# A change to a kernel

A Trainium2 kernel in raw Bass. Each change is traced through the code before it is run; then its result is given, and at the end why.

## The inputs

From the reference program:

~~~python
kernel_name = 'mk_gnn_ffn_d2_gnn_r16_b7a4e7'
~~~

The reference program's inputs, by name, type and shape:

~~~text
x: float32 [6250, 256]
src: int32 [100000]
dst: int32 [100000]
edge_attr_64: float32 [100000, 64]
L0_gnn_W_fc: float32 [256, 256]
L0_gnn_W_e: float32 [64, 256]
L0_gnn_attn_h: float32 [8, 32]
L0_gnn_attn_e: float32 [8, 32]
L0_gnn_attn_t: float32 [8, 32]
L0_gnn_bias: float32 [8, 32]
L0_ffn_sW1: float32 [256, 256]
L0_ffn_sb1: float32 [256]
L0_ffn_sW2: float32 [256, 128]
L0_ffn_sb2: float32 [128]
L0_ffn_sW3: float32 [128, 256]
L0_ffn_sb3: float32 [256]
L0_ffn_eW1: float32 [4, 256, 128]
L0_ffn_eb1: float32 [4, 128]
L0_ffn_eW2: float32 [4, 128, 64]
L0_ffn_eb2: float32 [4, 64]
L0_ffn_eW3: float32 [4, 64, 256]
L0_ffn_eb3: float32 [4, 256]
L0_ffn_gW: float32 [256, 4]
L0_ffn_gb: float32 [4]
L1_gnn_W_src: float32 [256, 256]
L1_gnn_gamma: float32 [256]
L1_gnn_beta: float32 [256]
L1_ffn_router_w: float32 [32, 256]
L1_ffn_router_b: float32 [32]
L1_ffn_W1: float32 [32, 256, 64]
L1_ffn_b1: float32 [32, 64]
L1_ffn_W2: float32 [32, 64, 256]
L1_ffn_b2: float32 [32, 256]
~~~

## The kernel

This version passes the check below. Parts that the changes do not touch are left out, as marked.

~~~python
from contextlib import ExitStack, contextmanager
import concourse.bass as bass
from concourse import mybir
fp32 = mybir.dt.float32
bf16 = mybir.dt.bfloat16
i32 = mybir.dt.int32
u32 = mybir.dt.uint32
ALU = mybir.AluOpType
ACT = mybir.ActivationFunctionType
AX = mybir.AxisListType
P = 125
N, E, D = 6250, 100000, 256
NT = N // P
EP = 128
ES = 784
# ... lines 16 to 18 left out
KD = D // 128
H0, HD = 8, 32
DE = 64
NG, SH1, SH2, EH1, EH2 = 4, 256, 128, 128, 64
NE, EH = 32, 64
HB = NE * EH // 128
NR = N + 2 + EP
RB = (N + 127) // 128
QB = 112
UT = 16
# ... lines 29 to 32 left out
LOW = -1.0e30
SKIP = 4000000
GT = 2
GC = GT * P
WROW = 32
# ... lines 38 to 41 left out
GF = 4
# ... lines 43 to 75 left out
def program(nc, x, src, dst, edge_attr, W_fc, W_e, attn_h, attn_e, attn_t, bias, sW1, sb1, sW2, sb2, sW3, sb3,
            eW1, eb1, eW2, eb2, eW3, eb3, gW, gb, W_src, gamma, beta, router_w, router_b, W1, b1, W2, b2, out):
# ... lines 78 to 90 left out
    with ctx:
# ... lines 92 to 96 left out
        def sem(name):
            current[-1][1].append(current[-1][0].enter_context(nc.semaphore(name)))
            return current[-1][1][-1]
        def gather_sem(name):
            return ctx.enter_context(nc.semaphore(name))
# ... lines 102 to 114 left out
        sem.gather = lambda name, n=1: [gather_sem(f"{name}{k}") for k in range(n)]
        pace = {e: ctx.enter_context(nc.semaphore(f"pace_{e}")) for e in ("pe", "act", "dve", "pool", "sp")}
        MEAN = sb(ctx, "MEAN", [P, NT])
        RSTD = sb(ctx, "RSTD", [P, NT])
        ST = sb(ctx, "ST", [P, NT * 6])
        ident = sb(ctx, "ident", [128, 128])
        iota = sb(ctx, "iota", [128, 128])
# ... lines 122 to 136 left out
        with ExitStack() as early:
# ... lines 138 to 141 left out
            with phase():
                constants(nc, sem, ident, iota, below, ones, epsc, FIRSTI, RANKI)
                front(nc, sb, ps, sem, sems, x, src, dst, edge_attr, W_fc, attn_h, attn_t, W_e, attn_e, GX, a_in, ident,
                      iota, below, epsc, FT, ETD, STARTD, PRED, CONTD, CONTP, RANKD, MEAN, RSTD, ST, RDEG, FIRSTI, RANKI,
                      SRCT, RELT, GOES, BASEI, CONTU, WHOLE, RSUMD, GE)
            F = ffn_buffers(sb, early)
            with phase(), ExitStack() as s:
                ACC = sb(s, "ACC0", [128, KD * NR])
                attend(nc, sb, ps, sem, sems, pace, FT, PRED, CONTU, WHOLE, GX, a_in, ident, iota, SRCT, RELT, GOES, BASEI, ACC,
                       F, ffn_weights(F, sW1, sb1, sW2, sb2, sW3, sb3, eW1, eb1, eW2, eb2, eW3, eb3, gW, gb), GE,
                       (x, X, xm_in, bias, F["BI"], bi_in))
                rank_rows(nc, sb, ps, sem, sems, pace, "a", ident, None, ACC, RSUMD)
            with phase():
                gated_experts(nc, sb, ps, sem, sems, RSUMD, RANKI, XND, F, xm_in, bi_in, X, ST, MEAN, RSTD, ident, ones, epsc,
                              SORTD)
        with phase(), ExitStack() as s:
            ACC = sb(s, "ACC1", [128, KD * NR])
            sum_segments(nc, sb, ps, sem, sems, pace, "b", XND, iota, SRCT, RELT, BASEI, ACC)
            rank_rows(nc, sb, ps, sem, sems, pace, "b", ident, W_src, ACC, RSUMD)
# ... lines 161 to 167 left out
        with phase():
            put = mean_route(nc, sb, ps, sem, sems, RSUMD, RANKI, RDEG, gamma, beta, W1, W2, b2, Z, M1, M2, X, ST, MEAN, RSTD,
                             ident, iota, below, epsc, router_w, router_b, PAY, POSI, TE1, TE2, SORTD)
            expert_tiles(nc, sb, ps, sem, sems, SORTD, put, TE1, TE2, M1, b1, M2, ident, out)
def constants(nc, sem, ident, iota, below, ones, epsc, FIRSTI, RANKI):
    set0 = sem("const_set")
    with nc.Block() as block:
        @block.gpsimd
        def _(pool):
# ... lines 177 to 182 left out
            nc.gpsimd.iota(iota[:, :], pattern=[[1, 128]], base=0, channel_multiplier=0,
# ... lines 184 to 189 left out
def norm_stats(nc, sb, sem, tag, X, ST, MEAN, RSTD, epsc, rows=False):
# ... lines 191 to 214 left out
def front(nc, sb, ps, sem, sems, x, src, dst, edge_attr, W_fc, attn_h, attn_t, W_e, attn_e, GX, a_in, ident, iota, below,
# ... lines 216 to 227 left out
    with ExitStack() as s:
# ... lines 229 to 238 left out
        F = sb(s, "F", [EP, ES * H0])
# ... lines 240 to 244 left out
        FB = F[:, :].bitcast(bf16)
# ... lines 246 to 307 left out
        with nc.Block() as block:
            @block.sync
            def _(sp):
                dv = dst[0:EF * ES].rearrange("(p j) -> p j", j=ES)
                dl = dst[EF * ES:E].rearrange("(o j) -> o j", o=1)
                NB = E // (QB * EP)
                QL = E // EP - NB * QB
                sv = src[NB * QB * EP:(NB * QB + QL) * EP].rearrange("(q p) -> q p", p=EP)
                sl = src[(NB * QB + QL) * EP:E].rearrange("(o p) -> o p", o=1)
# ... lines 317 to 336 left out
                sp.dma_start(AH[:, :], attn_h.rearrange("h d -> (h d)").partition_broadcast(128)).then_inc(w_in, 16)
                sp.dma_start(AT[:, :], attn_t.rearrange("h d -> (h d)").partition_broadcast(128)).then_inc(w_in, 16)
# ... lines 339 to 348 left out
                sp.dma_start(AE[:, :], attn_e.rearrange("h d -> (h d)").partition_broadcast(128)).then_inc(we_in, 16)
                sp.dma_start(QI[:, 0:NB, :], src[0:NB * QB * EP].rearrange("(b q p) -> q b p", q=QB, p=EP)).then_inc(q_in, 16)
                sp.dma_start(QI[0:QL, NB, :], sv).then_inc(q_in, 16)
                sp.dma_start(QI[QL:QL + 1, NB, 0:E % EP], sl).then_inc(q_in, 16)
# ... lines 353 to 390 left out
                sp.dma_start(CONTU[:, 0:NCH * EP], CONTP.unsqueeze(0).to_broadcast([H0, UT, NCH * EP])).then_inc(cu_in, 16)
# ... lines 392 to 394 left out
                sp.dma_start(F[:, :], STARTD.rearrange("(p j) h -> p (j h)", j=ES)).then_inc(f_in, 16)
# ... lines 396 to 404 left out
            def _(pool):
# ... lines 406 to 419 left out
                for t in range(GF * UT):
# ... lines 421 to 516 left out
            def _(act):
                def copy_edges(c):
                    if c >= 2:
                        act.wait_ge(sc_ready, c - 1)
                    for h in range(2):
                        act.wait_ge(e_T[h], c + 1)
                        w = C // 4 * EP
                        nc.scalar.activation(eT[c % 2][:, h * w:(h + 1) * w], pE[h][:, 0:w], ACT.Copy).then_inc(e_copied[h], 1)
                def keep(c):
# ... lines 526 to 528 left out
                    nc.scalar.activation(V[:, c * C * H0:(c + 1) * C * H0], pS[:, 0:C * H0], ACT.Copy).then_inc(v_ready, 1)
# ... lines 530 to 533 left out
                def copy_turned(g):
# ... lines 535 to 537 left out
                    nc.scalar.activation(xnT[g % 2][:, :], pT[:, 0:GT * KD * P], ACT.Copy).then_inc(xT_ready, 1)
                def rows(g):
# ... lines 540 to 544 left out
                    for m in range(GT):
                        i = g * GT + m
                        nc.scalar.activation(row[g % 2][:, m, :], pF[m][0:P, 0:D + H0], ACT.Copy)
                        last = nc.scalar.activation(ETS[0:P, i * H0:(i + 1) * H0], pF[m][0:P, D + H0:WX], ACT.Copy)
# ... lines 549 to 566 left out
            def _(dve):
# ... lines 568 to 579 left out
                def onehots(c):
                    if c >= HS:
                        dve.wait_ge(hot_used, c - HS + 1)
                    for to, a, w in ((hotA, DA, P), (hotB, DB, NT)):
                        last = nc.vector.tensor_tensor(to[c % HS], iota[:, 0:w].unsqueeze(1).to_broadcast([EP, C, w]),
                                                       a[:, c * C:(c + 1) * C].unsqueeze(2).to_broadcast([EP, C, w]),
# ... lines 586 to 686 left out
                nc.vector.tensor_tensor_scan(RK[:, :], ONE[:, 0:1].to_broadcast([EP, ES]), RK[:, :], 0.0, ALU.mult, ALU.add)
# ... lines 688 to 709 left out
                def head(h):
                    return F[:, :].rearrange("p (j h) -> p j h", h=H0)[:, :, h]
# ... lines 712 to 716 left out
                for h in range(NPT):
                    dve.wait_ge(v_ready, (h + 1) * (NCH // NPT))
                    a = slice(h * HF * H0, (h + 1) * HF * H0)
                    nc.vector.tensor_tensor(V[:, a], V[:, a], F[:, a], ALU.add).then_inc(parts_ready, 1)
def attend(nc, sb, ps, sem, sems, pace, FT, PRED, CONTU, WHOLE, GX, g_in, ident, iota, SRCT, RELT, GOES, BASEI, ACC,
           FFN, weights, GE, more):
# ... lines 723 to 725 left out
    with ExitStack() as s:
# ... lines 727 to 738 left out
        for n, o in (("f", 0), ("fs", EP), ("top", 3 * EP - 1), ("tot", 4 * EP - 1)):
            U[n] = UB[:, o:o + EP]
        PEN = UB[:, 5 * EP - 1:6 * EP]
        ENDS = UB[:, EP - 1:5 * EP:EP]
        WPEN = sb(s, "WPEN", [128, NCH])
        HSEL = sb(s, "HSEL", [128, H0])
        MSEL = sb(s, "MSEL", [128, UT])
        HSELT = sb(s, "HSELT", [H0, 128])
        FSEL = sb(s, "FSEL", [H0, KD, 128])
        Q = sb(s, "Qends", [128, 7, UT])
        QS = sb(s, "QS", [H0, 7 * UT])
        MR = sb(s, "MR", [H0, UT + 1])
        TR = sb(s, "TR", [H0, UT + 1])
        XA = sb(s, "XA", [H0, 3, UT])
        R = {n: sb(s, f"R_{n}", [H0, UT]) for n in ("pc", "mn", "d0", "d1", "ta", "tw", "tn", "sb", "sn", "be", "aw", "an")}
        FL = sb(s, "FL", [128, KD, 2 * HT + SL * UT])
        def first_at(h):
            return h * HT
        def carry_at(k, h):
            return 2 * HT + k * UT + h * HT
        VAL = [sb(s, f"VAL{h}", [128, KD, HT]) for h in range(2)]
        FT1 = [sb(s, f"FT1{h}", [128, KD, HT]) for h in range(2)]
        BU = sb(s, "BU", [128, UT])
        BU1 = sb(s, "BU1", [128, 1])
        WP = sb(s, "WP", [H0, UT + 1])
        AL = [sb(s, f"AL{k}", [128, 2, KD, UT]) for k in range(SL)]
        pU = ps(s, "pU", [128, 512])
        pQ = ps(s, "apQ", [128, 512])
        pV = ps(s, "apV", [128, 512])
        pL = ps(s, "apL", [128, 512])
        NBK = 4
        pA = [ps(s, f"apA{m}", [128, 512]) for m in range(NBK)]
        MQ, SQ, FQ, GQ, CQ, PQ, WQ = range(7)
# ... lines 772 to 778 stand in the diff
        bu_ready = sem("own_shares")
        a_ready, at_ready = sem("attn_U"), sem("attn_T")
        hot, hot_free, w_ready = sem("ahot"), sem("ahot_free"), sem("aweighted")
        fc_ready, val_ready = sems("firsts_ready", 2), sems("firsts_done", 2)
        prod, pfree = sems("aprod", NBK), sems("abank_free", NBK)
        fw_in, fw_set, fw_pad = sem("ffn_w_in"), sem("ffn_w_set"), sem("ffn_w_pad")
        CPB = UT // NBK
        WB = 4
        WG = UT // WB
        def slots_of(k, i):
            return (k + 1) % SL, i + (k + 1) // SL
        with nc.Block() as block:
            @block.gpsimd
            def _(pool):
                for one in (HSEL, HSELT):
                    nc.gpsimd.memset(one[:, :], 1.0).then_inc(sel, 1)
                nc.gpsimd.memset(FSEL[:, :, :], 1.0).then_inc(sel, 1)
                pool.wait_ge(sel, 3)
                n = 3
                for one, pat, base, mul in ((HSEL, [[-UT, H0]], 0, 1), (HSEL, [[UT, H0]], UT - 1, -1),
                                            (HSELT, [[1, 128]], 0, -UT), (HSELT, [[-1, 128]], UT - 1, UT)):
                    nc.gpsimd.affine_select(out=one[:, :], in_=one[:, :], compare_op=ALU.is_ge, fill=0.0,
                                            base=base, pattern=pat, channel_multiplier=mul).then_inc(sel, 1)
                    n += 1
                    pool.wait_ge(sel, n)
                for sign, base in ((1, 0), (-1, HD - 1)):
                    nc.gpsimd.affine_select(out=FSEL[:, :, :], in_=FSEL[:, :, :], compare_op=ALU.is_ge, fill=0.0, base=base,
                                            pattern=[[128 * sign, KD], [sign, 128]], channel_multiplier=-HD * sign).then_inc(sel, 1)
                    n += 1
                    pool.wait_ge(sel, n)
                nc.gpsimd.iota(BU[:, :], pattern=[[-1, UT]], base=0, channel_multiplier=1,
# ... lines 810 to 822 stand in the diff
                                                pattern=[[128, SEL.shape[1]], [1, 128]], channel_multiplier=-EH2).then_inc(fw_pad, 1)
                        pool.wait_ge(fw_pad, 2)
                        nc.gpsimd.affine_select(out=SEL[:, :, :], in_=SEL[:, :, :], compare_op=ALU.is_ge, fill=0.0, base=EH2 - 1,
                                                pattern=[[-128, SEL.shape[1]], [-1, 128]], channel_multiplier=EH2)
                    if m % WB == 0 and c >= GS:
                        pool.wait_ge(prod[NBK - 1], (c - GS) * CPB + m // NBK + 1)
                    pool.indirect_dma_start(G[c % GS][:, m, :], None, FT[:, :],
                                            bass.IndirectOffsetOnAxis(ap=SRCT[:, t:t + 1], axis=0)
                                            ).then_inc(g_in[c % GS], 16)
            @block.sync
            def _(sp):
                pv = PRED.rearrange("(t p) h -> p t h", p=EP)
                def load(c, k, i, more=True):
                    sp.wait_ge(pre_free, c + 1)
# ... lines 837 to 842 stand in the diff
                xv = x.rearrange("(p i) d -> p (i d)", i=NT)
                sp.dma_start(BI[:, :], bias.rearrange("h d -> (h d)").partition_broadcast(P)).then_inc(bi_in, 16)
                for n, (i0, i1) in enumerate(XPARTS):
                    used = max(c for c in range(NCH) if c % GS < SL and c % GS * UT * RW < i1 * D)
                    sp.wait_ge(prod[NBK - 1], (used + 1) * CPB)
                    for one in PARTS:
                        sp.dma_start(X[one, i0 * D:i1 * D], xv[one, i0 * D:i1 * D]).then_inc(xm_in[n], 16)
                sp.wait_ge(fw_in, 16 * len(weights))
            @block.scalar
            def _(act):
                regs = [[act.alloc_register(f"abase{h}_{m}") for m in range(HT)] for h in range(2)]
                acc = ACC[:, :].rearrange("p (c r) -> p c r", c=KD)
                def penalties(c):
                    nc.scalar.activation(CT[:, :], CONTU[:, ds(c * EP, EP + 1)], ACT.Copy)
                    nc.scalar.activation(PEN[:, :], CONTU[:, ds(c * EP, EP + 1)], ACT.Identity, bias=LOWC[:, :],
                                         scale=-LOW).then_inc(pen_ready, 1)
                def exponentials(c):
                    act.wait_ge(v_ready, c + 1)
                    nc.scalar.activation(U["ex"][:, :], U["less"][:, :], ACT.Exp).then_inc(x_ready, 1)
# ... lines 862 to 871 stand in the diff
                    for j in range(HT):
                        r = act.snap(regs[h][j], min_val=0, max_val=N + 1)
# ... lines 874 to 881 stand in the diff
                            m = h * HT + j
                            if more and m in steps:
                                steps[m](c + 1)
                            b = m % NBK
                            act.wait_ge(prod[b], c * CPB + m // NBK + 1)
                            r = act.snap(regs[h][j], min_val=0, max_val=N + 1)
                            sums = pA[b][:, 0:KD * HW].rearrange("p (c r) -> p c r", c=KD)
                            f = first_at(h) + j
                            n = carry_at(k, h) + j + 1 if m < UT - 1 else carry_at((k + 1) % SL, 0)
                            act.drain()
                            nc.scalar.activation(acc[:, :, ds(r + 1, EP - 1)], sums[:, :, 1:EP], ACT.Copy)
                            nc.scalar.activation(FL[:, :, f:n + 1:n - f], sums[:, :, 0:HW:EP], ACT.Copy).then_inc(pfree[b], 1)
                        act.wait_ge(pfree[NBK - 1], c * CPB + (h + 1) * (CPB // 2) + 1)
                        act.sem_inc(fc_ready[h], 1)
                        if h == 0:
                            finish(1, c + 1)
                    if not (isinstance(c, int) and c + 2 >= NCH):
                        penalties(c + 2)
                    finish(0, c + 1)
                act.load(regs[1], BASEI[0:1, 0:HT])
                act.wait_ge(set_ready, 1)
                unrolled(NCH, SL, first, rest)
                finish(1, NCH + 1)
            @block.tensor
            def _(pe):
                pe.sem_inc(hot_free, 2)
                for b in range(NBK):
                    pe.sem_inc(pfree[b], 1)
                def scores(c):
                    pe.wait_ge(e_ready, c + 1)
                    nc.tensor.transpose(pU[:, 0:EP], SC[:, :, :].rearrange("p h m -> p (h m)"),
                                        ident[0:EP, 0:EP]).then_inc(u_ready, 1)
                def ends(c):
# ... lines 915 to 929 left out
                def first(c, k, i):
                    scores(c)
                    pe.wait_ge(sel2, 1)
                    for step in (ends, own_shares, attention, shares_before):
                        step(c)
# ... lines 935 to 955 left out
            def _(dve):
# ... lines 957 to 966 left out
                nc.vector.tensor_copy(pL[0:EP, 256:256 + EP], iota[0:EP, 0:EP])
# ... lines 968 to 974 left out
                def scores(c, k, i):
# ... lines 976 to 979 left out
                    dve.sem_inc(pre_free, 1)
                    nc.vector.scalar_tensor_tensor(SC[:, :, :], SC[:, :, :], SLOPE, SC[:, :, :], ALU.mult,
                                                   ALU.max).then_inc(e_ready, 1)
                def onehots(c, k, h):
# ... lines 984 to 986 left out
                    nc.vector.tensor_tensor(HOT[c % 2][:, h * HT:(h + 1) * HT, 0:EP],
                                            pL[0:EP, 256:256 + EP].unsqueeze(1).to_broadcast([EP, HT, EP]),
                                            RELT[:, ds(c * UT + h * HT, HT)].unsqueeze(2).to_broadcast([EP, HT, EP]),
# ... lines 990 to 1000 left out
                def sums(c):
# ... lines 1002 to 1009 left out
                    nc.vector.tensor_tensor(Q[:, 0:5, :], pL[:, 400:400 + UT].unsqueeze(1).to_broadcast([128, 5, UT]),
                                            ENDS.unsqueeze(2).to_broadcast([128, 5, UT]), ALU.mult).then_inc(q_ready, 1)
# ... lines 1012 to 1062 left out
                def weight(c, k, n):
# ... lines 1064 to 1067 left out
                    nc.vector.tensor_tensor(v, v, pV[0:EP, 0:128].rearrange("p (h m) -> p h m", m=UT)[:, :, m:m + WB].rearrange("p h m -> p m h").unsqueeze(3)
                                            .to_broadcast([EP, WB, H0, HD]), ALU.mult).then_inc(w_ready, 1)
# ... lines 1070 to 1118 left out
def sum_segments(nc, sb, ps, sem, sems, pace, tag, TABLE, iota, SRCT, RELT, BASEI, ACC):
# ... lines 1120 to 1122 left out
    with ExitStack() as s:
# ... lines 1124 to 1141 left out
        with nc.Block() as block:
# ... lines 1143 to 1170 left out
            def _(act):
                def group(r, g, k):
                    k2 = k % 2
                    nc.scalar.activation(NREL[k2][:, :], RELT[:, ds(g * K, K)], ACT.Copy, scale=-1.0)
                    act.drain()
                    for m in range(K):
                        nc.scalar.activation(OFF[k2][:, m, :], iota[0:EP, 0:EP], ACT.Abs, bias=NREL[k2][:, m:m + 1])
                    act.drain()
                    act.wait_ge(prod[last_bank(k)], r * 2 + k // 2 + 1)
                    nc.scalar.activation(HOT[k2][:, :, :], OFF[k2][:, :, :], ACT.Relu, bias=1.0,
                                         scale=-1.0).then_inc(hot[k2], 1)
                groups(act, group)
            @block.vector
            def _(dve):
                nc.vector.memset(ACC[:, :], 0.0)
                dve.drain()
                regs = [dve.alloc_register(f"base_{tag}{m}") for m in range(K)]
                acc = ACC[:, :].rearrange("p (c r) -> p c r", c=KD)
# ... lines 1189 to 1202 left out
def rank_rows(nc, sb, ps, sem, sems, pace, tag, ident, weight, ACC, RSUMD):
    K = 7
    with ExitStack() as s:
# ... lines 1206 to 1212 left out
        with nc.Block() as block:
            @block.scalar
            def _(act):
                v = ACC[:, :].rearrange("p (c r) -> p c r", c=KD)
                for k in range(K):
                    act.sem_inc(t_ready[k], 1)
                with act.Fori(0, RB // K) as g:
                    for k in range(K):
                        hold(act, t_ready[k], g + 1, pace["act"])
                        nc.scalar.activation(col[k][:, :].rearrange("p (c r) -> p c r", c=KD),
                                             v[:, :, ds((g * K + k) * 128, 128)], ACT.Copy).then_inc(c_ready[k], 1)
# ... lines 1224 to 1228 left out
                    for k in range(K):
                        hold(pe, c_ready[k], g + 1, pace["pe"])
                        hold(pe, r_ready[k], g + 1, pace["pe"])
                        for c in range(KD):
                            if weight is None:
                                last = nc.tensor.transpose(pT[k][:, c * 128:(c + 1) * 128], col[k][:, c * 128:(c + 1) * 128],
                                                           ident[:, :])
                            else:
                                last = nc.tensor.matmul(pT[k][:, 0:D], col[k][:, c * 128:(c + 1) * 128], W[:, c, :],
                                                        start=(c == 0), stop=(c == KD - 1))
                        last.then_inc(t_ready[k], 1)
            @block.vector
            def _(dve):
                for k in range(K):
                    dve.sem_inc(r_ready[k], 1)
                with dve.Fori(0, RB // K) as g:
                    for k in range(K):
                        hold(dve, t_ready[k], g + 2, pace["dve"])
                        hold(dve, r_out[k], g * 16 + 16, pace["dve"])
                        nc.vector.tensor_copy(row[k][:, :], pT[k][:, 0:D]).then_inc(r_ready[k], 1)
            @block.sync
            def _(sp):
                if weight is not None:
                    sp.dma_start(W[:, :, :], weight.rearrange("(k p) n -> p k n", p=128)).then_inc(w_in, 16)
                for k in range(K):
                    sp.sem_inc(r_out[k], 16)
                with sp.Fori(0, RB // K) as g:
                    for k in range(K):
                        hold(sp, r_ready[k], g + 2, pace["sp"])
                        sp.dma_start(RSUMD[ds((g * K + k) * 128, 128), :], row[k][:, :]).then_inc(r_out[k], 16)
                for k in range(K):
                    sp.wait_ge(r_out[k], 16 * (RB // K + 1))
# ... lines 1261 to 1267 stand in the diff
    loads = [
        (F["S1"][:, :, :], sW1.rearrange("(k p) n -> p k n", p=128)),
        (F["S2"][:, :, :], sW2.rearrange("(k p) n -> p k n", p=128)),
# ... lines 1271 to 1277 stand in the diff
    for k in range(KD):
        loads.append((F["E1"][:, k, :, :], eW1[:, k * 128:(k + 1) * 128, :].rearrange("e p n -> p e n")))
    for b in range(NG * EH2 // 128):
        for h in range(2):
            a = slice(h * EH2, (h + 1) * EH2)
            loads.append((F["E3"][a, b, :], eW3[2 * b + h, :, :]))
            loads.append((F["C2"][a, b:b + 1], eb2[2 * b + h, :].rearrange("(p o) -> p o", o=1)))
    for e in range(NG):
        loads.append((F["E2"][:, e, :], eW2[e, :, :]))
    return loads
def gated_experts(nc, sb, ps, sem, sems, RSUMD, RANKI, XND, F, x_in, bi_in, X, ST, MEAN, RSTD, ident, ones, epsc, SORTD):
    NB = NG * EH2 // 128
    YC = 5
    NY = NT // YC
    parts = [(0, YC), (YC, 2 * YC), (2 * YC, 5 * YC), (5 * YC, NT)]
    XC = 16
    pieces = [(0, XC), (XC, 2 * XC), (2 * XC, NT - 4), (NT - 4, NT)]
    with ExitStack() as s:
        S1, S2, S3, E1, E2, E3, OB3, GW, GBB, B1, B2, C1, C2, SEL, PADT, BI = (F[n] for n in (
            "S1", "S2", "S3", "E1", "E2", "E3", "OB3", "GW", "GBB", "B1", "B2", "C1", "C2", "SEL", "PADT", "BI"))
        Y = [sb(s, f"Y{k}", [128, YC * D]) for k in range(2)]
        MV = [sb(s, f"MVm{k}", [P, NT, 2]) for k in range(2)]
        SD = [sb(s, f"SDm{k}", [P, NT]) for k in range(2)]
        NROW = [sb(s, f"nrow{k}", [P, XC * D]) for k in range(2)]
        y_in, y_free = sem.gather("y_in", 2), sem("y_free")
        n_ready, n_out = sem("nrow_ready"), sems("nrow_out", 2)
        c_ready, r_ready, kc_ready, kr_ready = sem("rows_centred"), sem("rows_scaled"), sem("kept_centred"), sem("kept_scaled")
        cleared = sem("sorted_cleared")
        xn = [sb(s, f"fxn{k}", [P, D]) for k in range(GT)]
        xT = [sb(s, f"fxT{k}", [128, KD, GC]) for k in range(2)]
        h1 = sb(s, "h1", [128, KD, GC])
        h2 = sb(s, "h2", [128, GC])
        e1 = sb(s, "e1", [128, NG, GC])
        e2 = sb(s, "e2", [128, NB, GC])
        e2w = sb(s, "e2w", [128, NB, GC])
        wT = [sb(s, f"wT{k}", [WROW + NG + 1, GC]) for k in range(2)]
        GWP = sb(s, "gate_rows", [P, GT, 128 // WROW, WROW])
        g_ = {n: sb(s, f"gate_{n}", [P, GT, NG]) for n in ("l", "p", "eq", "m1", "q", "w")}
        r_ = {n: sb(s, f"gred_{n}", [P, GT]) for n in ("mx", "sum", "v1", "v2", "d", "e", "f", "t")}
        pT = ps(s, "fpT", [128, 512])
        pG = ps(s, "fpG", [128, 512])
# ... lines 1319 to 1328 left out
        NM = KD + 1 + NG + NB
# ... lines 1330 to 1340 left out
        with nc.Block() as block:
            @block.sync
            def _(sp):
                sp.dma_start(SORTD.rearrange("(t p) c -> p t c", p=128),
                             PADT[:, :].unsqueeze(1).to_broadcast([128, TL, PW])).then_inc(cleared, 16)
# ... lines 1346 to 1358 left out
            def _(dve):
# ... lines 1360 to 1365 left out
                def attended(q):
# ... lines 1367 to 1373 left out
                    nc.vector.tensor_tensor(y, y, BI[:, :].unsqueeze(1).to_broadcast([P, YC, D]), ALU.add)
# ... lines 1375 to 1383 left out
                def scale(r):
                    dve.wait_ge(r_ready, r + 1)
                    i0, i1 = parts[r]
                    nc.vector.reciprocal(RSTD[:, i0:i1], SD[0][:, i0:i1])
                    dve.drain()
                def keep(n):
                    i0, i1 = pieces[n]
                    dve.wait_ge(kr_ready, n + 1)
                    nc.vector.reciprocal(RSTD[:, i0:i1], SD[1][:, i0:i1])
                    dve.drain()
                    if n >= 2:
                        dve.wait_ge(n_out[n % 2], 32 * (n // 2))
                    for i in range(i0, i1):
                        last = nc.vector.tensor_scalar(NROW[n % 2][:, (i - i0) * D:(i - i0 + 1) * D], X[:, i * D:(i + 1) * D],
                                                       MEAN[:, i:i + 1], RSTD[:, i:i + 1], ALU.subtract, ALU.mult)
                    last.then_inc(n_ready, 1)
                def spread(v):
                    return v[:, :].unsqueeze(2).to_broadcast([P, GT, NG])
                def first_max(v, top, mark):
                    nc.vector.tensor_reduce(r_[top][:, :], v[:, :, :], AX.X, ALU.max)
                    dve.drain()
                    nc.vector.tensor_tensor(g_["eq"][:, :, :], v[:, :, :], spread(r_[top]), ALU.is_equal)
                    nc.vector.memset(r_["t"][:, :], 1.0)
                    dve.drain()
                    for e in range(NG):
                        nc.vector.tensor_tensor(mark[:, :, e], g_["eq"][:, :, e], r_["t"][:, :], ALU.mult)
                        dve.drain()
                        if e < NG - 1:
                            nc.vector.tensor_tensor(r_["t"][:, :], r_["t"][:, :], mark[:, :, e], ALU.subtract)
                            dve.drain()
                def normed(g):
                    for m in range(GT):
                        i = g * GT + m
                        nc.vector.tensor_scalar(xn[m][:, :], X[:, ds(i * D, D)], MEAN[:, ds(i, 1)],
# ... lines 1418 to 1424 stand in the diff
                    dve.drain()
                    nc.vector.tensor_tensor(g_["l"][:, :, :], g_["l"][:, :, :], spread(r_["mx"]),
                                            ALU.subtract).then_inc(gx_ready, 1)
                    dve.wait_ge(ex_ready, g * 2 + 1)
                    nc.vector.tensor_reduce(r_["sum"][:, :], g_["p"][:, :, :], AX.X, ALU.add)
                    dve.drain()
                    nc.vector.reciprocal(r_["sum"][:, :], r_["sum"][:, :])
                    dve.drain()
                    nc.vector.tensor_tensor(g_["p"][:, :, :], g_["p"][:, :, :], spread(r_["sum"]), ALU.mult)
                    dve.drain()
                    first_max(g_["p"], "v1", g_["m1"])
                    nc.vector.scalar_tensor_tensor(g_["q"][:, :, :], g_["m1"][:, :, :], -4.0, g_["p"][:, :, :],
                                                   ALU.mult, ALU.add)
                    dve.drain()
                    first_max(g_["q"], "v2", g_["w"])
                    nc.vector.tensor_tensor(r_["d"][:, :], r_["v2"][:, :], r_["v1"][:, :], ALU.subtract).then_inc(gx_ready, 1)
                def weigh(g, k):
                    dve.wait_ge(ex_ready, g * 2 + 2)
                    nc.vector.tensor_scalar(r_["f"][:, :], r_["e"][:, :], 1.0, None, ALU.add)
                    nc.vector.tensor_tensor(g_["w"][:, :, :], g_["w"][:, :, :], spread(r_["e"]), ALU.mult)
                    dve.drain()
                    nc.vector.reciprocal(r_["f"][:, :], r_["f"][:, :])
                    nc.vector.tensor_tensor(g_["w"][:, :, :], g_["w"][:, :, :], g_["m1"][:, :, :], ALU.add)
                    dve.drain()
                    nc.vector.tensor_tensor(GWP[:, :, 0:2, 0:NG], g_["w"][:, :, :].unsqueeze(2).to_broadcast([P, GT, 2, NG]),
                                            r_["f"][:, :].unsqueeze(2).unsqueeze(3).to_broadcast([P, GT, 2, NG]),
                                            ALU.mult).then_inc(w_ready, 1)
                    dve.wait_ge(wt_ready, g + 1)
                    nc.vector.tensor_copy(wT[k][:, :], pG[0:WROW + NG + 1, 256:256 + GC]).then_inc(wt_copied, 1)
                def first(g, k):
                    nc.vector.memset(GWP[:, :, :, :], 0.0)
                    dve.drain()
                    nc.vector.memset(GWP[:, :, 1, NG], 1.0)
                    attended(0)
                    measured(0)
                    scale(0)
# ... lines 1461 to 1464 left out
                def rest(g, k, more):
                    if g == 1:
                        scale(1)
                    for r in (2, 3):
                        if g == parts[r][1] // YC - 1:
                            scale(r)
# ... lines 1471 to 1477 left out
                    nc.vector.tensor_tensor(e2w[:, :, :], e2[:, :, :],
                                            pW[:, 0:NB * GC].rearrange("p (b c) -> p b c", c=GC), ALU.mult).then_inc(e2w_ready, 1)
# ... lines 1480 to 1500 left out
            def _(act):
                def normed(g, k):
                    act.wait_ge(t_ready, g + 1)
                    nc.scalar.activation(xT[k][:, :, :].rearrange("p c (k q) -> p k c q", q=P),
                                         pT[:, 0:GT * KD * P].rearrange("p (k c q) -> p k c q", c=KD, q=P),
                                         ACT.Copy).then_inc(x_ready, 1)
                def exp_gates(g):
                    act.wait_ge(gx_ready, g * 2 + 1)
                    nc.scalar.activation(g_["p"][:, :, :], g_["l"][:, :, :], ACT.Exp).then_inc(ex_ready, 1)
# ... lines 1510 to 1524 left out
                def rest(g, k, more):
# ... lines 1526 to 1534 left out
                    for n in range(KD):
                        mid(n, h1[:, n, :], B1[:, n:n + 1])
                    for e in range(NG):
                        mid(KD + e, e1[:, e, :], C1[:, e:e + 1])
                        if e == 1:
                            exp_second(g)
                    if more:
                        normed(g + 1, 1 - k)
                    mid(KD + NG, h2[:, :], B2[:, :])
                    for b in range(NB):
                        mid(KD + NG + 1 + b, e2[:, b, :], C2[:, b:b + 1])
                    act.wait_ge(m_read[bank[NM - 1]], (g + 1) * per[bank[NM - 1]] + 1)
                    act.sem_inc(e2_ready, 1)
                    if g == 0:
                        root(1)
                    if more:
                        exp_gates(g + 1)
                    else:
                        kept(len(pieces) - 1)
                unrolled(NGR, 2, lambda c, k, i: first(c, k), lambda c, k, i, more: rest(c, k, more))
            @block.tensor
            def _(pe):
                for b in range(3):
                    pe.sem_inc(m_read[b], 1)
                for m in range(GT):
                    pe.sem_inc(o_read[m], 1)
                pe.sem_inc(l_read, 1)
                pe.sem_inc(wt_copied, 1)
                def turn(g):
                    pe.wait_ge(xn_ready, g * GT + GT)
                    for m in range(GT):
                        for c in range(KD):
                            last = nc.tensor.transpose(pT[:, (m * KD + c) * P:(m * KD + c + 1) * P],
                                                       xn[m][:, c * 128:(c + 1) * 128], ident[0:P, 0:P])
                    last.then_inc(t_ready, 1)
                def logits(g, k):
# ... lines 1571 to 1577 stand in the diff
                    last.then_inc(l_ready, 1)
                def weights(g):
                    pe.wait_ge(w_ready, g + 1)
                    for m in range(GT):
                        last = nc.tensor.transpose(pG[:, 256 + m * P:256 + (m + 1) * P],
                                                   GWP[:, m, :, :].rearrange("p q e -> p (q e)"), ident[0:P, 0:P])
                    last.then_inc(wt_ready, 1)
                def first(g, k):
                    turn(g)
                    logits(g, k)
                def rest(g, k, more):
                    def mid(n, pairs):
                        pe.wait_ge(m_read[bank[n]], g * per[bank[n]] + n // 3 + 1)
                        for c, (w, v) in enumerate(pairs):
                            last = nc.tensor.matmul(pM[bank[n]][:, 0:GC], w, v, start=(c == 0), stop=(c == len(pairs) - 1))
                        last.then_inc(m_ready[bank[n]], 1)
                    def halves(n, b):
                        pe.wait_ge(m_read[bank[n]], g * per[bank[n]] + n // 3 + 1)
                        for h in range(2):
                            last = nc.tensor.matmul(pM[bank[n]][h * EH2:(h + 1) * EH2, 0:GC], E2[:, 2 * b + h, :],
                                                    e1[:, 2 * b + h, :], start=True, stop=True)
                        last.then_inc(m_ready[bank[n]], 1)
                    for n in range(KD):
                        mid(n, [(S1[:, c, n * 128:(n + 1) * 128], xT[k][:, c, :]) for c in range(KD)])
                    for e in range(NG):
                        mid(KD + e, [(E1[:, c, e, :], xT[k][:, c, :]) for c in range(KD)])
                    weights(g)
                    if more:
                        turn(g + 1)
                    for b in range(3):
                        n = max(n for n in range(KD + NG) if bank[n] == b)
                        pe.wait_ge(m_read[b], g * per[b] + n // 3 + 2)
                    mid(KD + NG, [(S2[:, c, :], h1[:, c, :]) for c in range(KD)])
                    for b in range(NB):
                        halves(KD + NG + 1 + b, b)
                    pe.wait_ge(wt_copied, g + 2)
                    for b in range(NB):
                        m, a = b, slice(b * P, (b + 1) * P)
                        last = nc.tensor.matmul(pW[:, b * GC:(b + 1) * GC], SEL[:, b, :], wT[k][0:NG, :], start=True, stop=True)
                        if b == NB - 1:
                            last.then_inc(wb_ready, 1)
                        pe.wait_ge(o_read[m], g + 1)
                        nc.tensor.matmul(pO[m][0:P, 0:D], wT[k][WROW:WROW + NG + 1, a], OB3[WROW:WROW + NG + 1, :],
# ... lines 1621 to 1623 left out
                    pe.wait_ge(m_read[bank[KD + NG]], g * per[bank[KD + NG]] + (KD + NG) // 3 + 2)
# ... lines 1625 to 1628 left out
                    for m in range(GT):
                        a = slice(m * P, (m + 1) * P)
                        for b in range(NB):
                            last = nc.tensor.matmul(pO[m][0:P, 0:D], e2w[:, b, a], E3[:, b, :], start=False, stop=(b == NB - 1))
                        last.then_inc(o_ready[m], 1)
                unrolled(NGR, 2, lambda c, k, i: first(c, k), lambda c, k, i, more: rest(c, k, more))
def mean_route(nc, sb, ps, sem, sems, RSUMD, RANKI, RDEG, gamma, beta, W1, W2, b2, Z, M1, M2, X, ST, MEAN, RSTD, ident, iota,
# ... lines 1636 to 1640 left out
    with ExitStack() as s:
# ... lines 1642 to 1664 left out
        with ExitStack() as one:
# ... lines 1666 to 1670 left out
            with nc.Block() as block:
                @block.sync
                def _(sp):
# ... lines 1674 to 1676 left out
                    sp.dma_start(RBB[:, :], router_b.partition_broadcast(P)).then_inc(rw_in, 16)
# ... lines 1678 to 1732 left out
                def _(act):
                    act.wait_ge(nmr, 1)
                    def normed(q):
                        for m in range(K):
# ... lines 1737 to 1739 left out
                            nc.scalar.activation(xn[m][:, :], X[:, i * D:(i + 1) * D], ACT.Identity, bias=NMR[:, i:i + 1],
                                                 scale=RSTD[:, i:i + 1]).then_inc(x_ready[m], 1)
                    normed(0)
                    for q in range(NT // K):
                        for m in range(K):
                            i = q * K + m
                            act.wait_ge(t_ready[m], q + 1)
                            nc.scalar.activation(ZC[:, :, i * P:(i + 1) * P], pT[m][:, 0:2 * P].rearrange("p (c q) -> p c q", c=KD),
                                                 ACT.Copy).then_inc(b_read[m], 1)
# ... lines 1749 to 1799 left out
        with nc.Block() as block:
# ... lines 1801 to 1814 left out
            def _(pool):
                nc.gpsimd.iota(IDEC[:, :], pattern=[[-1, NE]], base=NE, channel_multiplier=0,
# ... lines 1817 to 1821 left out
                nc.gpsimd.iota(IDF[:, :], pattern=[[1, NT]], base=0, channel_multiplier=NT,
# ... lines 1823 to 1832 left out
            def _(act):
                def relu(g):
# ... lines 1835 to 1837 left out
                    for c in range(KD):
                        last = nc.scalar.activation(zr[k][:, c, :], ZC[:, c, g * GC:(g + 1) * GC], ACT.Relu,
                                                    bias=SH[:, c:c + 1], scale=SC[:, c:c + 1])
                    last.then_inc(zr_ready, 1)
                def copy(g):
# ... lines 1843 to 1846 left out
                    nc.scalar.activation(xT[k][:, :, :].rearrange("p c (k q) -> p k c q", q=P),
                                         pX[k][:, 0:GT * KD * P].rearrange("p (k c q) -> p k c q", c=KD, q=P),
                                         ACT.Copy).then_inc(xt_ready, 1)
                def payload(g):
                    if g == 0:
                        act.wait_ge(pads, 1)
                    nc.scalar.activation(PAY[0:P, g * GT:(g + 1) * GT, 0:D],
                                         X[:, g * GT * D:(g + 1) * GT * D].rearrange("p (m d) -> p m d", d=D),
                                         ACT.Copy).then_inc(pay_ready, 1)
# ... lines 1856 to 1875 left out
                nc.scalar.activation(PAY[0:P, :, D], MV[:, :, 0], ACT.Copy)
                nc.scalar.activation(PAY[0:P, :, D + 1], RSTD[:, :], ACT.Copy)
                nc.scalar.activation(PAY[0:P, :, PW - 1], IDF[:, :], ACT.Copy).then_inc(pay_ready, 1)
# ... lines 1879 to 1924 left out
            def _(dve):
                nc.vector.memset(UNE[:, :], 1.0)
                def choose(q):
                    o = slice(q * CH * GT, (q + 1) * CH * GT)
                    v, mx = LG[:, o, :], MX[:, o]
                    best = mx.unsqueeze(2).to_broadcast([P, CH * GT, NE])
# ... lines 1931 to 1934 left out
                    nc.vector.tensor_tensor(v, v, RSTD[:, o].unsqueeze(2).to_broadcast([P, CH * GT, NE]), ALU.mult)
                    dve.drain()
                    nc.vector.tensor_tensor(TW, MR[:, :].unsqueeze(2).to_broadcast([P, CH * GT, NE]),
                                            WS[:, :].unsqueeze(1).to_broadcast([P, CH * GT, NE]), ALU.mult)
                    nc.vector.tensor_tensor(v, v, RBB[:, :].unsqueeze(1).to_broadcast([P, CH * GT, NE]), ALU.add)
# ... lines 1940 to 1948 left out
                    nc.vector.tensor_tensor(v, v, IDEC[:, :].unsqueeze(1).to_broadcast([P, CH * GT, NE]), ALU.mult)
# ... lines 1950 to 1997 left out
                nc.vector.tensor_tensor(CUM[:, :, :], CUM[:, :, :], OFFS[:, :].unsqueeze(2).to_broadcast([P, NE, NT]), ALU.add)
# ... lines 1999 to 2007 left out
                for q in range(2):
                    nc.vector.tensor_tensor(ge, iota[0:1, q * HL:(q + 1) * HL].unsqueeze(2).to_broadcast([1, HL, NE]),
                                            CTL[0:1, :].unsqueeze(1).to_broadcast([1, HL, NE]), ALU.is_ge)
# ... lines 2011 to 2020 left out
def expert_tiles(nc, sb, ps, sem, sems, SORTD, put, TE1, TE2, M1, b1, M2, ident, out):
# ... lines 2022 to 2024 left out
    with ExitStack() as s:
# ... lines 2026 to 2043 left out
        with nc.Block() as block:
            @block.sync
            def _(sp):
                sp.dma_start(B1B[:, :], b1.rearrange("e h -> (e h)").partition_broadcast(128)).then_inc(b_in, 16)
# ... lines 2048 to 2111 left out
            def _(act):
                for j in range(TL + 2):
                    if j < TL:
# ... lines 2115 to 2117 left out
                        nc.scalar.activation(xT[j % 2][:, :], pT[j % 2][:, 0:KD * 128], ACT.Copy).then_inc(x_ready, 1)
# ... lines 2119 to 2182 left out
~~~

## The check

Each version is built for the chip and then run in the instruction-level simulator with its race detector on. The run must end, and the outputs must be finite and agree with the reference within bounds. A version can fail by a data race, a semaphore race, a deadlock, NaN or inf, wrong values, a read of memory that it has not written, or a refusal by the build. The simulator fills memory that was never written with NaN and refuses most reads of bytes that still belong to an earlier tile.

## Change 1, to the kernel above

~~~diff
--- before.py
+++ after.py
@@ -772,7 +772,7 @@
         sel, sel2 = sem("sel_set"), sem("sel_T")
         set_ready = sem("attend_set")
         pre_in = sems("pre_in", SL)
-        pre_free, acc_zero = sem("pre_free"), sem("acc_zeroed")
+        pre_free = sem("pre_free")
         e_ready, u_ready, v_ready, x_ready = sem("scores_T"), sem("scores_U"), sem("scores_less_max"), sem("scores_exp")
         pen_ready, q_ready, qs_ready = sem("pen_ready"), sem("ends_ready"), sem("ends_by_head")
         xa_ready, xe_ready, s_ready, su_ready = sem("chain_args"), sem("chain_exp"), sem("shares_ready"), sem("shares_before")
@@ -810,13 +810,12 @@
                                allow_small_or_imprecise_dtypes=True).then_inc(sel2, 1)
                 for t in range(GF * UT, ES):
                     c, m = divmod(t, UT)
-                    if t == GF * UT:
-                        nc.gpsimd.memset(ACC[:, :], 0.0).then_inc(acc_zero, 1)
                     if t == GS * UT:
-                        PADT, SEL = FFN["PADT"], FFN["SEL"]
+                        PADT, SEL, GW = FFN["PADT"], FFN["SEL"], FFN["GW"]
+                        nc.gpsimd.memset(GW[:, :, :], 0.0).then_inc(fw_set, 1)
                         nc.gpsimd.memset(PADT[:, 0:PW - 1], 0.0)
                         nc.gpsimd.memset(PADT[:, PW - 1:PW], float(SKIP)).then_inc(fw_set, 1)
-                        pool.wait_ge(fw_set, 1)
+                        pool.wait_ge(fw_set, 2)
                         nc.gpsimd.memset(SEL[:, :, :], 1.0).then_inc(fw_pad, 1)
                         pool.wait_ge(fw_pad, 1)
                         nc.gpsimd.affine_select(out=SEL[:, :, :], in_=SEL[:, :, :], compare_op=ALU.is_ge, fill=0.0, base=0,
@@ -837,6 +836,7 @@
                     sp.dma_start(PRE[k][:, :, :], pv[:, ds(c * UT, UT), :]).then_inc(pre_in[k], 16)
                 sp.sem_inc(pre_free, SL)
                 unrolled(NCH, SL, lambda c, k, i: None, load)
+                sp.wait_ge(fw_set, 2)
                 for to, of in weights:
                     sp.dma_start(to, of, allow_slow_non_contiguous=True).then_inc(fw_in, 16)
                 x, X, xm_in, bias, BI, bi_in = more
@@ -862,10 +862,17 @@
                 def chain(c):
                     act.wait_ge(xa_ready, c + 1)
                     nc.scalar.activation(XA[:, :, :], XA[:, :, :], ACT.Exp).then_inc(xe_ready, 1)
+                def clear(h):
+                    half = KD * NR // 2
+                    nc.scalar.activation(ACC[:, h * half:(h + 1) * half], iota[:, 0:1].to_broadcast([128, half]), ACT.Copy,
+                                         scale=0.0)
                 def first(c, k, i):
                     act.sem_inc(fc_ready[1], 1)
-                    for step in (penalties, exponentials, chain):
-                        step(c)
+                    penalties(c)
+                    clear(0)
+                    exponentials(c)
+                    clear(1)
+                    chain(c)
                     penalties(c + 1)
                 def finish(h, n):
                     act.wait_ge(val_ready[h], n)
@@ -874,8 +881,6 @@
                         nc.scalar.activation(acc[:, :, ds(r, 1)], VAL[h][:, :, j:j + 1], ACT.Copy)
                 def rest(c, k, i, more):
                     steps = {3: exponentials, 9: chain}
-                    if c == 0:
-                        act.wait_ge(acc_zero, 1)
                     for h in range(2):
                         act.load(regs[h], BASEI[0:1, ds(c * UT + h * HT, HT)])
                         for j in range(HT):
@@ -1261,7 +1266,7 @@
 def ffn_buffers(sb, s):
     NB = NG * EH2 // 128
     shapes = {"S1": [128, KD, SH1], "S2": [128, KD, SH2], "S3": [128, D], "E1": [128, KD, NG, EH1], "E2": [128, NG, EH2],
-              "E3": [128, NB, D], "OB3": [WROW + NG + 1, D], "GW": [128, KD, NG], "GBB": [P, NG], "B1": [128, KD], "B2": [128, 1],
+              "E3": [128, NB, D], "OB3": [WROW + NG + 1, D], "GW": [128, KD, 128], "GBB": [P, NG], "B1": [128, KD], "B2": [128, 1],
               "C1": [128, NG], "C2": [128, NB], "SEL": [NG, NB, 128], "PADT": [128, PW], "BI": [P, D]}
     return {n: sb(s, f"ffn_{n}", shape) for n, shape in shapes.items()}
 def ffn_weights(F, sW1, sb1, sW2, sb2, sW3, sb3, eW1, eb1, eW2, eb2, eW3, eb3, gW, gb):
@@ -1271,7 +1276,7 @@
         (F["S3"][:, :], sW3[:, :]),
         (F["OB3"][WROW:WROW + NG, :], eb3[:, :]),
         (F["OB3"][WROW + NG:WROW + NG + 1, :], sb3.rearrange("(o n) -> o n", o=1)),
-        (F["GW"][:, :, :], gW.rearrange("(k p) n -> p k n", p=128)), (F["GBB"][:, :], gb.partition_broadcast(P)),
+        (F["GW"][:, :, 0:NG], gW.rearrange("(k p) n -> p k n", p=128)), (F["GBB"][:, :], gb.partition_broadcast(P)),
         (F["B1"][:, :], sb1.rearrange("(k p) -> p k", p=128)), (F["B2"][:, :], sb2.rearrange("(p o) -> p o", o=1)),
         (F["C1"][:, :], eb1.rearrange("e p -> p e")),
     ]
@@ -1418,7 +1423,7 @@
                                                 RSTD[:, ds(i, 1)], ALU.subtract, ALU.mult).then_inc(xn_ready, 1)
                 def gates(g):
                     dve.wait_ge(l_ready, g + 1)
-                    nc.vector.tensor_tensor(g_["l"][:, :, :], pG[0:P, 0:GT * NG].rearrange("p (k e) -> p k e", e=NG),
+                    nc.vector.tensor_tensor(g_["l"][:, :, :], pG[0:P, 0:GT * 128].rearrange("p (k e) -> p k e", e=128)[:, :, 0:NG],
                                             GBB[:, :].unsqueeze(1).to_broadcast([P, GT, NG]), ALU.add).then_inc(l_read, 1)
                     dve.drain()
                     nc.vector.tensor_reduce(r_["mx"][:, :], g_["l"][:, :, :], AX.X, ALU.max)
@@ -1571,7 +1576,7 @@
                     pe.wait_ge(x_ready, g + 1)
                     pe.wait_ge(wt_copied, g + 1)
                     for m in range(GT):
-                        o = pG[0:P, m * NG:(m + 1) * NG]
+                        o = pG[0:P, m * 128:(m + 1) * 128]
                         for c in range(KD):
                             last = nc.tensor.matmul(o, xT[k][:, c, m * P:(m + 1) * P], GW[:, c, :], start=(c == 0),
                                                     stop=(c == KD - 1))
~~~

### Trace

1. The diff, hunk by hunk.
   - The semaphore `acc_zero` is dropped.
   - Pool loses the memset of `ACC`, gains a memset of `GW` that increments `fw_set`, and now waits for `fw_set` 2.
   - SP waits for `fw_set` 2 before the weight DMAs.
   - ACT gains `clear(h)`, called twice in `first`.
   - ACT loses the wait on `acc_zero` in `rest`.
   - `GW` grows from [128, 2, 4] to [128, 2, 128].
   - The `gW` load goes to `GW[:, :, 0:NG]`.
   - `gates` reads `pG` with a pitch of 128.
   - `logits` writes 128 columns per `m` in `pG`.

2. Coverage of the clear. `NR = N + 2 + EP` = 6250 + 2 + 128 = 6380, and `KD * NR` = 12760, so `half` = 6380. `clear(0)` writes columns 0 to 6379 and `clear(1)` writes 6380 to 12759. That is all of `ACC`, with no column missed.

3. Legality and value of the clear. The input is `iota[:, 0:1].to_broadcast([128, half])`, a step-0 SBUF read. The passing code broadcasts `ONE[:, 0:1]` in the same form. 6380 elements is under the 64K free-dimension limit that the Trainium skill's ScalarE page gives for SBUF. `ACT.Copy` with an immediate scale already stands in `NREL` (`scale=-1.0`). Is 0 times the input possibly NaN? `nc.gpsimd.iota(iota[:, :], pattern=[[1, 128]], base=0, channel_multiplier=0` filled column 0 with 0 in an earlier block, so the product is 0.

4. Who touches `ACC` in this block? The printed code shows only ACT: the range write in `rest` and the one-column write in `finish`. Both used to come after `act.wait_ge(acc_zero, 1)`. Can a range write now overtake the clear on ACT? The first trip, `c` = 0, `h` = 0, `j` = 0, waits for `prod[0]` and then runs `act.drain()` before `nc.scalar.activation(acc[:, :, ds(r + 1, EP - 1)], ...)`. The drain stands between both clears and the first range write. The first one-column write comes from `finish(1, c + 1)` after the whole `h` = 0 loop, so after eight drains if `HT` is `UT`/2. Middle and last trips lie further back still.

5. Is `first` run more than once, which would wipe sums? It takes `act.sem_inc(fc_ready[1], 1)` and primes `penalties(c)` and `penalties(c + 1)`, while `rest` does `penalties(c + 2)` and runs `exponentials` and `chain` for `c + 1`. Only a single call at `c` = 0 fits those counts. The body of `unrolled` is left out.

6. Does inserting the clears break an exchange in `first`? The order penalties, exponentials, chain, penalties stays, with each increment kept on its own instruction. `clear(0)` lies after `pen_ready` is raised and `clear(1)` after `x_ready`. Neither clear waits on anything, so ACT only runs later and no cycle appears. `ACC` shares no bytes with `CT`, `PEN`, `U` or `XA`, since all of them are live in the same stack.

7. Could the clear land on a buffer of `front` still in use? `front` ended its block before `attend` opened. Gathers left in flight target `GX` and `GE`, not `ACC`. The readers in `rank_rows` sit in a later block.

8. The `fw_set` values. At `t == GS * UT` Pool issues memset `GW` (+1), memset `PADT[:, 0:PW - 1]` (no increment) and memset of the last column (+1), then `pool.wait_ge(fw_set, 2)`. No other increment is printed, so 2 is the full total and cannot be reached without the `GW` memset. `GW` there is a name bound in Pool's function before use.

9. Could SP's new `wait_ge(fw_set, 2)` hang? It comes after all `PRE` loads, which need DVE's `pre_free`. Pool reaches `t == GS * UT` by issuing earlier gathers, none of which waits on `prod` because their `c` is below `GS`; the block stands before that iteration's `prod` wait. `GS` is not printed, but `PADT` and `SEL` were already set in this branch, so it is taken. Pool needs nothing from SP's weight loads to get there. The wait is met.

10. The `GW` bytes. The memset writes 256 columns and the DMA then writes 0 to 3 and 128 to 131 of each partition. The two overlap, and `sp.wait_ge(fw_set, 2)` orders the DMA after the memset's completion. Shapes: destination [128, 2, 4], source `"(k p) n -> p k n"` [128, 2, 4]. Columns 4 to 127 of each `c` hold zeros, so the wider matmul reads nothing unwritten. `sp.wait_ge(fw_in, 16 * len(weights))` still counts the same number of loads.

11. Space. `GW` goes from 32 to 1024 bytes per partition, +992. Many allocations are left out, so the total cannot be formed, and small growth is the only known fact.

12. PSUM layout. `m` = 0 writes `pG` 0 to 127, `m` = 1 writes 128 to 255. The transposes of `weights` write 256 to 380 and 381 to 505, and the copy reads 256 to 505. Nothing overlaps, and 512 fp32 columns are one bank. Each output is [125, 128], from stationary [128, 125] and moving `GW[:, c, :]` [128, 128].

13. Accumulation bits. `m` = 0 runs start then stop before `m` = 1 starts. The second start clears the bank's bits, but group 0 is finished and its data stays, which agrees with the skill's PSUM page. Logits and gate transposes are separate in PE order and accumulate onto nothing of each other.

14. Reads against writes in that bank. `gates(g)` waits for `l_ready`, raised by the last matmul. `weights(g)` waits for `w_ready`, raised after DVE's read of the logits. `logits(g + 1)` waits for `wt_copied` g + 2: one priming increment plus the copy of `g`, which DVE makes after `gates(g)`. For g = 0 the priming increment is enough. The wider columns stay behind these waits.

15. The read in `gates`. `pG[0:P, 0:256]` viewed as [125, 2, 128] and cut to `[:, :, 0:NG]` gives [125, 2, 4], at columns 0 to 3 and 128 to 131. Those are the logits of `m` = 0 and 1. It matches the output and the `GBB` broadcast, with one PSUM input only. Other uses of `GW` may lie in left-out lines, but the load, matmul and read agree.

16. Weighing. No printed line gives a fault. The riskiest new access is ACT's own clear of `ACC` ahead of its dynamic writes, closed by `act.drain()` before the first range write; next is the `GW` memset against its DMA, closed by `sp.wait_ge(fw_set, 2)`. What remains is the unseen space total and hidden uses. The version is expected to pass.

Verdict before the run: it passes the check (chance of passing: 90 in 100).

### Result

The version passed the check. It also gave the right result on a Trainium2 chip.

## Why change 1 passed

A near version deadlocked:

~~~text
DeadlockException: Deadlock detected!
simulate(): machine quiescent with 32 timeline(s) still parked — deadlock:
  Core 0: PE waits for DVE, DVE waits for ACT, ACT waits for PE.
  The program has branches, so an instruction said to be still to come may never run.
  Core 0: PE is stuck at I-22341 (Matmult, kernel.py:921): ends_ready (Sem197) is 0 and must be >= 1. DVE I-25629 (TensorTensor, kernel.py:1015) would add 1, but comes 14 instructions after I-25613, where DVE is stuck; 48 more instructions would add to it.
  Core 0: DVE is stuck at I-25613 (TensorScalarPtr, kernel.py:9
~~~

From that version to this one:

~~~diff
--- before.py
+++ after.py
@@ -863,10 +863,10 @@
                     act.wait_ge(xa_ready, c + 1)
                     nc.scalar.activation(XA[:, :, :], XA[:, :, :], ACT.Exp).then_inc(xe_ready, 1)
-                def first(c, k, i):
-                    act.sem_inc(fc_ready[1], 1)
                 def clear(h):
                     half = KD * NR // 2
                     nc.scalar.activation(ACC[:, h * half:(h + 1) * half], iota[:, 0:1].to_broadcast([128, half]), ACT.Copy,
                                          scale=0.0)
+                def first(c, k, i):
+                    act.sem_inc(fc_ready[1], 1)
                     penalties(c)
                     clear(0)
~~~

The riskiest place is the start of ACT's `first(c, k, i)`. It must still issue `penalties(c)`, `exponentials(c)` and `chain(c)` around the new clears. In this version they stand in `first` itself, after `act.sem_inc(fc_ready[1], 1)`.

In the near version `def clear(h):` came after that increment. The lines from `penalties(c)` on therefore became the body of `clear`, which nothing outside it called. `first` was left with the increment alone, so the priming penalties with their `pen_ready` increments, the first exponentials and the first chain were never issued, and `ACC` was never cleared.

The message fits. PE is stuck because `ends_ready` is 0. DVE, which would raise it, is stuck 14 instructions earlier, waiting for ACT. The message is cut before it names that semaphore; it is likely `pen_ready`. ACT had gone on to `rest` and waits for PE, likely at `act.wait_ge(prod[b], c * CPB + m // NBK + 1)`. The rule comes from the code: every engine must issue its first-trip increments before it waits on a product that depends on them.

The removed `acc_zero` wait is replaced by order on one engine. Both clears are on ACT, and `act.drain()` stands before the first range write. In the weight buffer, `sp.wait_ge(fw_set, 2)` puts the `gW` load after the `GW` memset.

The trace in hindsight. Step 6 decided it: the order penalties, exponentials, chain is kept inside `first`, with each increment still issued. Step 4 covers the lost `acc_zero` wait with the drain. Recounted: `NR` 6380, `half` 6380, growth 992 bytes, transposes at columns 256 to 505.

Step 5 rested on the left-out body of `unrolled`. Step 7 leaned on unseen uses of `GX`. Step 9 did not have the value of `GS`, and step 11 could form no total. The result settles the space doubt, and the values on the chip speak against a repeated clear and against an unseen use of `GW` at the old pitch.

To carry over. When a helper is added beside an engine's first-trip function in Bass, check by indentation that the priming calls still belong to the function that is called. When a zeroing moves to the engine that later writes the buffer, find the wait on the zeroing's completion or the explicit drain between the two.
